# A change to a kernel

A Trainium2 kernel in raw Bass. Each change is traced through the code before it is run; then its result is given, and at the end why.

## The inputs

The reference program's inputs, by name, type and shape:

~~~text
x: float32 [32, 32, 512]
ctx_768: float32 [32, 257, 384]
mask_BxS_bk0: bool [32, 32]
L0_xattn_Wq: float32 [512, 512]
L0_xattn_Wkv: float32 [1024, 384]
L0_attn_Wq: float32 [512, 1024]
L0_attn_bq: float32 [1024]
L0_attn_Wk: float32 [512, 1024]
L0_attn_bk: float32 [1024]
L0_attn_Wv: float32 [512, 1024]
L0_attn_bv: float32 [1024]
L0_attn_Wb: float32 [512, 16]
L0_attn_bb: float32 [16]
L0_attn_Wfd: float32 [512, 16]
L0_attn_bfd: float32 [16]
L0_attn_fast_decay_bias: float32 [16]
L0_attn_Wsd: float32 [512, 16]
L0_attn_bsd: float32 [16]
L0_attn_slow_decay_bias: float32 [16]
L0_attn_Wfg: float32 [512, 16]
L0_attn_bfg: float32 [16]
L0_attn_Wsg: float32 [512, 16]
L0_attn_bsg: float32 [16]
L0_attn_Wg: float32 [512, 1024]
L0_attn_bg: float32 [1024]
L0_attn_onorm_w: float32 [64]
L0_attn_Wo: float32 [1024, 512]
L0_attn_bo: float32 [512]
L0_attn_resonance_flux: float32 []
L0_ffn_router_w: float32 [512, 8]
L0_ffn_gate_proj: float32 [8, 512, 1408]
L0_ffn_up_proj: float32 [8, 512, 1408]
L0_ffn_down_proj: float32 [8, 1408, 512]
~~~

## The kernel

This version passes the check below. Parts that the changes do not touch are left out, as marked.

~~~python
from contextlib import ExitStack, contextmanager
import concourse.bass as bass
from concourse import mybir
F32 = mybir.dt.float32
F32R = mybir.dt.float32r
U8 = mybir.dt.uint8
I32 = mybir.dt.int32
ALU = mybir.AluOpType
ACT = mybir.ActivationFunctionType
AX = mybir.AxisListType
P = 128
B, N, C = 32, 32, 512
TOK = B * N
NT = TOK // P
# ... lines 15 to 20 left out
H, DK = 16, 64
HC = H * DK // P
HALF = TOK // 2
TH = HALF // P
SG = B * H // P
BS = P // H
W = 8
NZ = 10
# ... lines 29 to 35 left out
RING = 4
# ... lines 37 to 43 left out
    def sem(name):
        made.append(nc.alloc_semaphore(name))
        return made[-1]
# ... lines 47 to 51 left out
        self.eng, self.sem, self.n, self.base = eng, sem, 0, 0
# ... lines 53 to 62 left out
def layer_norm(nc, tag, x_nat, xnT, ident, psum, row_scale=None, x_in=None, before=None, xn=None):
    with ExitStack() as ctx:
        sb = lambda name, shape: ctx.enter_context(nc.sbuf_tensor(tag + name, shape, F32))
        sem = lambda name: ctx.enter_context(nc.semaphore(tag + name))
# ... lines 67 to 121 left out
def second_norm(nc, x_nat, xnT, stats, oT, ident, psum):
    with ExitStack() as ctx:
        sb = lambda name, shape: ctx.enter_context(nc.sbuf_tensor("n2_" + name, shape, F32))
        sem = lambda name: ctx.enter_context(nc.semaphore("n2_" + name))
# ... lines 126 to 129 left out
        RING = 4
# ... lines 131 to 166 left out
def cross_attention(nc, d, ps, ident, x_nat, xnT, mask_scale, load_first_weights):
    with ExitStack() as ctx:
        sb = lambda name, shape: ctx.enter_context(nc.sbuf_tensor(name, shape, F32))
        sem = lambda name: ctx.enter_context(nc.semaphore(name))
# ... lines 171 to 176 left out
        oT = sb("oT", [P, KC, P])
# ... lines 178 to 180 left out
        sbr = lambda name, shape: ctx.enter_context(nc.sbuf_tensor(name, shape, F32R))
# ... lines 182 to 185 left out
        w_in, consts, vl_done, vl_copied, vl_out = (sem("xw_in"), sem("consts"), sem("vl_done"),
# ... lines 187 to 200 left out
        def constants(pool):
# ... lines 202 to 204 left out
            nc.gpsimd.affine_select(out=ident[:, :], in_=ident[:, :], compare_op=ALU.not_equal, fill=1.0, base=0,
                                    pattern=[[-1, P]], channel_multiplier=1).then_inc(consts, 1)
            nc.gpsimd.memset(block_mask[:, :, :], 0.0).then_inc(consts, 1)
            pool.wait_ge(consts, 3)
            for h in range(HG):
                nc.gpsimd.memset(block_mask[h * DX:(h + 1) * DX, h, :], 1.0).then_inc(consts, 1)
# ... lines 211 to 214 left out
        layer_norm(nc, "n1_", x_nat, xnT, ident, ps, row_scale=mask_scale[:, :], x_in=x_in,
                   before={"sync": load, "gpsimd": constants, "vector": mask_rows,
                           "tensor": lambda pe: pe.wait_ge(consts, 2)})
        def split_hi(act, s):
            nc.scalar.copy(ctx_hi[s][:, :, :, :], raw[:, :, :, 0:M - 1].rearrange("p a k m -> p k a m")).then_inc(hi_done, 1)
        def split_lo(s):
            nc.vector.tensor_tensor(ctx_lo[s][:, :, :, :], raw[:, :, :, 0:M - 1].rearrange("p a k m -> p k a m"),
                                    ctx_hi[s][:, :, :, :].bitcast(F32), ALU.subtract).then_inc(lo_done, 1)
        q_done, q_copied = sem("q_done"), sem("q_copied")
        with nc.Block() as block:
# ... lines 225 to 229 left out
            def _(act):
                act.wait_ge(w_in, 32)
                nc.scalar.copy(wkv_hi[:, :, :], wkv[:, :, :]).then_inc(wkv_split, 1)
# ... lines 233 to 235 left out
                nc.scalar.copy(k_last[:, :, :].rearrange("p c b -> p (c b)"), ps[6][:, 0:KC * B]).then_inc(kl_copied, 1)
            @block.tensor
            def _(pe):
                pe.wait_ge(wq_in, 16)
                for i in range(2 * KC):
                    c, hf = i % KC, i // KC
# ... lines 242 to 247 left out
                pe.wait_ge(w_in, 32)
# ... lines 249 to 257 left out
            def _(dve):
                for i in range(2 * KC):
                    c, hf = i % KC, i // KC
                    dve.wait_ge(q_done, i + 1)
                    nc.vector.tensor_copy(qT[:, c, hf * HALF:(hf + 1) * HALF], ps[i % 4]).then_inc(q_copied, 1)
                    if i == KC:
                        dve.wait_ge(wkv_split, 1)
                        nc.vector.tensor_tensor(wkv_lo[:, :, :], wkv[:, :, :], wkv_hi[:, :, :].bitcast(F32), ALU.subtract).then_inc(wkv_split, 1)
# ... lines 266 to 272 left out
def attend(nc, d, ps, ident, wkv_hi, wkv_lo, k_last, ctx_hi, ctx_lo, block_mask, qT, oT, vl_out,
           load_context, split_hi, split_lo, ctx_in, hi_done, lo_done, x_nat, stats, load_first_weights):
    with ExitStack() as ctx:
        sb = lambda name, shape: ctx.enter_context(nc.sbuf_tensor(name, shape, F32))
        sem = ctx.enter_context(cleared_semaphores(nc))
# ... lines 278 to 294 left out
        with nc.Block() as block:
# ... lines 296 to 311 left out
            def _(pe):
                def three(bank, parts, others):
                    hi, lo = parts
# ... lines 315 to 329 left out
                def values(b, j, s):
# ... lines 331 to 333 left out
                    for m in range(2):
                        three(ps[4 + m],
                              [lambda k, x=x: x[s[0]][:, k, s[1], m * P:(m + 1) * P] for x in (ctx_hi, ctx_lo)],
                              [lambda k, w=w: w[:, k, C:2 * C] for w in (wkv_hi, wkv_lo)]).then_inc(v_done, 1)
# ... lines 338 to 348 left out
                def turn(b, s, values_ahead):
                    pe.wait_ge(norm_done, b + 1)
                    for m in range(3):
                        if m > 0 and values_ahead:
                            pe.wait_ge(v_copied, (b + 1) * 2 + m)
                        if m == 2:
                            pe.transpose(ps[5][0:KC, 0:P], prob[s][:, :, M - 1], ident[:, :]).then_inc(t_done, 1)
                            break
                        rows, bank = P, [6, 4][m]
                        for c in range(KC):
                            mm = pe.transpose(ps[bank][0:rows, c * P:(c + 1) * P], prob[s][:, c, m * P:m * P + rows],
                                              ident[:, :])
                        mm.then_inc(t_done, 1)
# ... lines 362 to 402 left out
            def _(act):
                def take_values(b, s):
                    if not (isinstance(b, int) and b < 2):
                        act.wait_ge(o_done, b - 1)
                    for m in range(2):
                        act.wait_ge(v_done, b * 2 + m + 1)
                        nc.scalar.copy(val[s][:, m, :], ps[4 + m]).then_inc(v_copied, 1)
                def take_keys(j):
                    if not first(j):
                        act.wait_ge(s_done, j * 2 * KC)
                    nc.scalar.copy(kT[:, :, :, M - 1], k_last[:, :, bass.ds(j * 2, 2)].rearrange("p c a -> p a c")).then_inc(k_copied, 1)
                    for c in range(KC):
                        act.wait_ge(k_done, j * KC + c + 1)
                        nc.scalar.copy(kT[:, :, c, 0:M - 1], ps[c].rearrange("p (a m) -> p a m", a=2)).then_inc(k_copied, 1)
# ... lines 417 to 438 left out
            def _(dve):
# ... lines 440 to 457 left out
                def take_turned(b, s):
                    for m in range(2):
                        dve.wait_ge(t_done, b * 3 + m + 1)
                        nc.vector.tensor_copy(probT[s][:, m, :], ps[[6, 4][m]]).then_inc(t_copied, 1)
                    dve.wait_ge(t_done, b * 3 + 3)
                    nc.vector.tensor_tensor(probT_tail[s][:, :, :], ps[5][0:KC, 0:P][:, None, :].to_broadcast([KC, KC, P]),
                                            ident[0:KC, 0:KC][:, :, None].to_broadcast([KC, KC, P]), ALU.mult).then_inc(t_copied, 1)
# ... lines 465 to 504 left out
def project(nc, d, ps, ident, xnT, G, gt, phi, wz, rf, w_k, bias, wk_in):
    with ExitStack() as ctx:
        sb = lambda name, shape: ctx.enter_context(nc.sbuf_tensor(name, shape, F32))
        sem = lambda name: ctx.enter_context(nc.semaphore(name))
# ... lines 509 to 517 left out
        v_row = [sb(f"v_row{s}", [P, H * DK]) for s in range(2)]
# ... lines 519 to 523 left out
        w_in = [wk_in] + [sem(f"pw_in{n}") for n in "qvg"]
        zeroed, consts, bias_done = sem("g_zeroed"), sem("p_consts"), sem("g_bias_done")
# ... lines 526 to 536 left out
        with nc.Block() as block:
            @block.sync
            def _(sp):
                sp.dma_start(w[1][:, :, :], d["Wq"].rearrange("(k p) n -> p k n", p=P)).then_inc(w_in[1], 16)
                for g, name in enumerate(("b", "fd", "sd", "fg", "sg")):
                    sp.dma_start(w_gates[:, :, g * H:(g + 1) * H],
                                 d["W" + name].rearrange("(k p) h -> p k h", p=P)).then_inc(w_in[3], 16)
                    sp.dma_start(g_bias[g * H:(g + 1) * H, :], d["b" + name]).then_inc(w_in[3], 16)
                sp.wait_ge(zeroed, 1)
                sp.dma_start(g_bias2[H:2 * H, :], d["fast_decay_bias"]).then_inc(w_in[3], 16)
                sp.dma_start(g_bias2[2 * H:3 * H, :], d["slow_decay_bias"]).then_inc(w_in[3], 16)
                sp.dma_start(w[2][:, :, :], d["Wv"].rearrange("(k p) n -> p k n", p=P)).then_inc(w_in[2], 16)
                sp.dma_start(rf[:, :], d["rf"].to_broadcast([P, 1])).then_inc(rf_in, 16)
                for q in range(SG):
                    for t in (2 * q, 2 * q + 1):
# ... lines 552 to 557 left out
                        sp.dma_start(d["v_rows"][t * P:(t + 1) * P, :], v_row[t % 2][:, :]).then_inc(v_out[t % 2], 16)
# ... lines 559 to 561 left out
                    sp.dma_start(d["gates"][0:NG * H, cols], gates[:, :]).then_inc(gates_out, 16)
                    sp.dma_start(d["gates"][NG * H:(NG + 1) * H, cols], qq[:, :]).then_inc(gates_out, 16)
# ... lines 564 to 566 left out
                    for i in range(BS):
                        b = q * BS + i
                        rows = slice(i * H, (i + 1) * H)
                        sp.dma_start(G[rows, q, :, :, :].rearrange("h i e n -> h i (e n)"),
                                     d["gram"][b * N:(b + 1) * N, :].rearrange("i (h e) -> h i e", h=H)).then_inc(loaded[q], 16)
                        sp.dma_start(gt[rows, q, :, :],
                                     d["gates"].rearrange("(g h) t -> h g t", h=H)[:, :, b * N:(b + 1) * N]).then_inc(loaded[q], 16)
# ... lines 574 to 576 left out
            def _(pool):
                nc.gpsimd.memset(g_bias2[:, :], 0.0).then_inc(zeroed, 1)
                nc.gpsimd.memset(head_cols[:, :, :], 0.0).then_inc(consts, 1)
                pool.wait_ge(consts, 1)
                for c in range(HC):
                    for a in range(2):
                        nc.gpsimd.memset(head_cols[a * DK:(a + 1) * DK, c, 2 * c + a:2 * c + a + 1], 1.0).then_inc(consts, 1)
                pool.wait_ge(consts, 1 + 2 * HC)
# ... lines 585 to 593 left out
            def _(pe):
                def sum_squares(q, c):
                    if q == 0 and c == 0:
                        pe.wait_ge(consts, 1 + 2 * HC)
                    if q and c == 0:
                        pe.wait_ge(qq_used, q)
                    pe.wait_ge(sq_done, q * HC + c + 1)
                    pe.matmul(ps[6][0:H, 0:QT], head_cols[:, c, :], q_sq[c % 2][:, :],
                              start=(c == 0), stop=(c == HC - 1)).then_inc(qq_mm, 1)
                for q in range(SG):
                    cols = slice(q * QT, (q + 1) * QT)
                    n = q * JOBS
                    for part in (0, 1, 3, 2):
                        if q == 0:
                            pe.wait_ge(w_in[part], [64, 16, 16, 16 * (2 * NG + 2)][part])
# ... lines 609 to 626 left out
                    for t in (2 * q, 2 * q + 1):
                        tc = tile_cols(t)
                        for j in range(PAIRS):
# ... lines 630 to 634 left out
                            if j < 4:
                                for i in range(2):
                                    for a in range(2):
                                        rows = slice(a * DK, (a + 1) * DK)
                                        mm = pe.matmul(bank[a][:, i * 2 * P:(i + 1) * 2 * P], kqT[rows, 2 * j + i, 0, tc],
                                                       kqT[rows, 2 * j + i, :, tc], start=True, stop=True)
                            elif j < 6:
                                for i in range(4):
                                    for a in range(2):
                                        rows, c = slice(a * DK, (a + 1) * DK), (j - 4) * 4 + i
                                        mm = pe.matmul(bank[a][:, i * P:(i + 1) * P], vT[rows, c, tc], vT[rows, c, tc],
                                                       start=True, stop=True)
                            else:
                                for c in range(HC):
                                    mm = pe.transpose(bank[c // 4][:, (c % 4) * P:(c % 4 + 1) * P], vT[:, c, tc], ident[:, :])
                            mm.then_inc(pair_done, 1)
            def take_pair(eng, copy, a, t, j):
# ... lines 652 to 657 left out
                if j == 6:
                    if t >= 2:
                        eng.wait_ge(v_out[t % 2], 16 * (t // 2))
                    copy(v_row[t % 2][:, a * 512:(a + 1) * 512], bank).then_inc(used, 1)
                    return
                for b in range(BT):
# ... lines 664 to 670 left out
                    ins = copy(dst, src)
                ins.then_inc(used, 1)
            @block.scalar
            def _(act):
# ... lines 675 to 677 left out
                for q in range(SG):
# ... lines 679 to 681 left out
                    for part in (0, 1, 3, 2):
                        if part == 3 and q:
                            roots(q - 1)
                        for c in range(HC if part < 3 else 1):
                            act.wait_ge(pj_done, n + 1)
                            if part == 3:
# ... lines 688 to 690 left out
                                nc.scalar.activation(gates[:, :], ps[PJ_BANK[n % 3]][0:NG * H, 0:QT], ACT.Sigmoid,
# ... lines 692 to 696 left out
                            if part == 1:
                                act.wait_ge(pj_used, n + 1)
                                if q * HC + c >= 2:
                                    act.wait_ge(qq_mm, q * HC + c - 1)
                                nc.scalar.activation(q_sq[c % 2][:, :], kqT[:, c, 1, :], ACT.Square).then_inc(sq_done, 1)
                            n += 1
                    for t in (2 * q, 2 * q + 1):
                        for j in range(PAIRS):
                            take_pair(act, nc.scalar.copy, 1, t, j)
                roots(SG - 1)
            @block.vector
            def _(dve):
# ... lines 709 to 735 left out
                def diag(g, e):
                    flat = G[:, g, :, :, :].rearrange("p i e n -> p (i e n)")
                    return flat[:, e * N:e * N + (N - 1) * (3 * N + 1) + 1:3 * N + 1]
                def prepare(g):
# ... lines 740 to 744 left out
                    for x in range(0, N, W):
                        tt(bk[:, x:x + W, 0:x + W], G[:, g, x:x + W, 0, 0:x + W], bc(bk2[:, x:x + W, None], [W, x + W]), ALU.mult)
# ... lines 747 to 749 left out
                    link(tt(tmp[:, :], beta, kap[:, :], ALU.subtract))
# ... lines 751 to 762 left out
                    for x in range(0, N, W):
                        vv = G[:, g, x:x + W, 2, x:x + W]
                        tt(vv, vv, half_low[:, :, :], ALU.mult)
                    link(tt(wz[:, g, :, :, :], bc(cf[:, :, None, :], [N, 3, NZ]), bc(mix[:, None, :, :], [N, 3, NZ]), ALU.mult))
                def solve(g, steps):
                    ready = [None, None]
                    for i in steps:
                        parts = []
                        for e, lo, at in ((1, i, 0), (0, i + 1, N * N // 4)):
                            size = i * (N - lo)
                            if size:
                                parts.append((e, lo, prod[:, at:at + size].rearrange("p (j t) -> p j t", j=i)))
                        made = {}
                        for e, lo, part in parts:
                            if ready[e]:
                                need(ready[e])
                            made[e] = mark(tt(part, bc(bk[:, i, 0:i][:, :, None], [i, N - lo]), bc(G[:, g, i, e, lo:N][:, None, :], [i, N - lo]), ALU.mult))
                        for e, lo, part in parts:
                            need(made[e])
                            ready[e] = mark(tt(G[:, g, 0:i, e, lo:N], G[:, g, 0:i, e, lo:N], part, ALU.subtract))
                    need(max(r for r in ready if r))
                first, rest = range(N - 1, SPLIT, -1), range(SPLIT, 0, -1)
                dve.wait_ge(w_in[3], 16 * (2 * NG + 2))
                tt(g_bias[:, :], g_bias[:, :], g_bias2[:, :], ALU.add).then_inc(bias_done, 1)
                mixing()
                for q in range(SG):
# ... lines 789 to 795 left out
                    dve.wait_ge(qq_mm, (q + 1) * HC)
                    if q:
                        dve.wait_ge(gates_out, 32 * q)
                    nc.vector.tensor_copy(qq[:, :], ps[6][0:H, 0:QT]).then_inc(qq_used, 1)
# ... lines 800 to 806 left out
def recurrence(nc, d, ps, xnT, G, gt, phi, wz, rf, gate, wg, wo_in):
    with ExitStack() as ctx:
        sb = lambda name, shape: ctx.enter_context(nc.sbuf_tensor(name, shape, F32))
        sem = lambda name: ctx.enter_context(nc.semaphore(name))
        bg, ones = sb("bg_row", [1, HC, P]), sb("ones_row", [1, P])
        outw = sb("r_outw", [P, SG, N, N])
        blank = outw[:, 0, 0:C // N, :].rearrange("p j t -> p (j t)")
        prod = sb("r_prod", [P, PROD])
        z, zz, n2 = sb("r_z", [P, NZ, SG]), sb("r_zz", [P, SG, 3, NZ]), sb("r_n2", [P, 3, SG])
        pr, vp = [sb(f"r_pr{i}", [P, 2, SG, N]) for i in range(2)], sb("r_vp", [P, 2, SG, N])
        zr, sc = sb("r_zr", [P, 4, SG]), sb("r_sc", [P, 6, SG])
        dots = sb("r_dots", [P, 2, 2, SG, N])
        psi = [sb(f"r_psi{i}", [P, 2, SG, N]) for i in range(PSI)]
        cap = [sb(f"r_cap{i}", [P, 2, SG]) for i in range(PSI)]
        nm, root = sb("r_nm", [P, 2, SG]), sb("r_root", [P, 2, SG])
# ... lines 822 to 828 stand in the diff
            return ap.to_broadcast([P] + shape)
        with nc.Block() as block:
            @block.sync
            def _(sp):
                sp.dma_start(wg[:, :, :], d["Wg"].rearrange("(k p) n -> p k n", p=P)).then_inc(g_in, 16)
                for c in range(HC):
                    sp.dma_start(bg[:, c, :], d["bg"].rearrange("p c -> c p")[c:c + 1, :],
                                 allow_slow_non_contiguous=True).then_inc(g_in, 16)
                sp.wait_ge(zeroed, 4)
                sp.dma_start(d["x_slots"].rearrange("(s p) c -> p s c", p=P),
                             blank[:, None, :].to_broadcast([P, TILES, C])).then_inc(blank_out, 16)
                sp.dma_start(d["y_slots"][(TILES - 1) * P:TILES * P, :], blank).then_inc(blank_out, 16)
                sp.wait_ge(blank_out, 32)
                sp.wait_ge(g_done, 2 * NT)
                sp.dma_start(wg[:, :, :].rearrange("p k n -> p (k n)").rearrange("p (c n) -> p c n", c=HC),
                             d["Wo"].rearrange("(c p) n -> p c n", p=P)).then_inc(wo_in, 16)
                sp.wait_ge(out_done, N * POOL_STEPS)
# ... lines 846 to 851 stand in the diff
                nc.gpsimd.memset(z[:, NZ - 1:NZ, :], 1.0).then_inc(zeroed, 1)
                nc.gpsimd.memset(ones[:, :], 1.0).then_inc(zeroed, 1)
                nc.gpsimd.memset(outw[:, :, :, :], 0.0).then_inc(zeroed, 1)
                pool.wait_ge(zeroed, 4)
# ... lines 856 to 861 stand in the diff
                    pool.wait_ge(out_done, n + 1)
                    nc.gpsimd.tensor_tensor(outs[:, :, :, 0:m], psi[u][:, :, :, 0:m], bc(cg[:, :, :, None], [2, SG, m]),
                                            ALU.mult).then_inc(out_done, 1)
                    pool.wait_ge(out_done, n + 2)
                    nc.gpsimd.tensor_tensor(outsum[:, :, 0:m], outs[:, 0, :, 0:m], outs[:, 1, :, 0:m], ALU.add).then_inc(out_done, 1)
                    pool.wait_ge(out_done, n + 3)
                    nc.gpsimd.tensor_tensor(outw[:, :, 0:m, t], outsum[:, :, 0:m], G[:, :, 0:m, 1, t], ALU.mult).then_inc(out_done, 1)
            @block.tensor
            def _(pe):
                pe.wait_ge(g_in, 16 * (HC + 1))
                pe.wait_ge(zeroed, 3)
                for n in range(2 * NT):
                    t, hf = n // 2, n % 2
                    if n >= 8:
                        pe.wait_ge(g_used, n - 7)
                    for k in range(KC):
                        pe.matmul(ps[n % 8], xnT[:, k, t * P:(t + 1) * P], wg[:, k, hf * 512:(hf + 1) * 512], start=(k == 0), stop=False)
                    pe.matmul(ps[n % 8], ones[:, :], bg[:, hf * 4:(hf + 1) * 4, :].rearrange("o c p -> o (c p)"),
                              start=False, stop=True).then_inc(g_done, 1)
            @block.scalar
            def _(act):
                for t in range(N):
# ... lines 884 to 886 left out
                    if 0 <= n < 2 * NT:
                        act.wait_ge(g_done, n + 1)
                        nc.scalar.copy(gate[:, n // 2, (n % 2) * 8:(n % 2 + 1) * 8, :].rearrange("p h k -> p (h k)"), ps[n % 8]).then_inc(g_used, 1)
                act.wait_ge(g_used, 2 * NT)
                for t in range(NT):
                    rows = gate[:, t, :, :].rearrange("p h k -> p (h k)")
                    nc.scalar.activation(rows, rows, ACT.Silu)
            @block.vector
            def _(dve):
# ... lines 896 to 907 left out
                def weights(t):
                    return mark(tt(pr[t % 2][:, :, :, 0:t], psi[(t - 1) % PSI][:, :, :, 0:t], bc(G[:, None, :, 0:t, 0, t], [2, SG, t]), ALU.mult))
# ... lines 910 to 912 left out
                for t in range(N):
                    u, m, nxt = t % PSI, t + 1, t + 1
                    rows, parts, at = [], [], 0
                    if nxt < N:
                        need(pr_ready)
                        rows = [(x, min(x + W, nxt + 1), min(x + W, nxt)) for x in range(0, nxt + 1, W)]
                        for lo, hi, cols in rows:
                            size = 2 * SG * (hi - lo) * cols
                            parts.append(prod[:, at:at + size].rearrange("p (a s i j) -> p a s i j", a=2, s=SG, i=hi - lo))
                            at += size
                    def products(x, a):
                        if x < len(rows):
                            lo, hi, cols = rows[x]
                            ins = tt(parts[x][:, a], G[:, :, lo:hi, 2, 0:cols], bc(pr[nxt % 2][:, a, :, None, 0:cols], [SG, hi - lo, cols]), ALU.mult)
                            return mark(ins)
                    def sums(x):
                        if x < len(rows):
                            lo, hi, cols = rows[x]
                            need(made[x])
                            return mark(red(vp[:, :, :, lo:hi].rearrange("p a s i -> p (a s) i"),
# ... lines 933 to 977 left out
                        dots_ready = mark(tt(dots[:, a, :, :, 0:nxt], vp[:, :, :, 0:nxt], bc(pr[nxt % 2][:, a, None, :, 0:nxt], [2, SG, nxt]), ALU.mult))
                    need(phi_ready)
                    psi_done = spread_states(nxt)
                    need(pairs)
                    tt(z[:, 0:2, :], vp[:, :, :, nxt], sc[:, 0:2, :], ALU.mult)
                    tt(z[:, 6:8, :], n2[:, 0:2, :], sc[:, 2:4, :], ALU.mult)
                    z_ready = mark(tt(z[:, 8:9, :], n2[:, 2:3, :], sc[:, 5:6, :], ALU.mult))
# ... lines 985 to 1002 stand in the diff
        W_IN = 16 * 3
        O_BANK, T_BANK, Y_BANK = 0, 4, 6
# ... lines 1005 to 1011 stand in the diff
                        sp.wait_ge(o_done, t - 1)
                    for i in range(BT):
                        b = t * BT + i
                        sp.dma_start(outw[s][i * N:(i + 1) * N, :, i * N:(i + 1) * N],
                                     d["outw"][b * H:(b + 1) * H, :].rearrange("h (j t) -> j h t", j=N)).then_inc(t_in[s], 16)
                    sp.dma_start(v_row[s][:, :, :].rearrange("p h k -> p (h k)"), d["v_rows"][t * P:(t + 1) * P, :]).then_inc(t_in[s], 16)
                    if t == 0:
                        for a in range(2):
                            sp.dma_start(w_norm[a * DK:(a + 1) * DK, :], d["onorm_w"]).then_inc(w_in, 16)
                        sp.dma_start(bo[:, :], d["bo"].to_broadcast([P, C])).then_inc(w_in, 16)
# ... lines 1022 to 1029 stand in the diff
                    s = t % 2
                    pe.wait_ge(t_in[s], 16 * (BT + 1) * (t // 2 + 1))
                    if t >= 2:
                        pe.wait_ge(o_squared, 2 * (t - 1))
                        pe.wait_ge(o_gated, 2 * (t - 1))
                    for h in range(H):
# ... lines 1036 to 1062 stand in the diff
            @block.scalar
            def _(act):
                def square(t):
                    act.wait_ge(o_done, t + 1)
                    if t:
                        act.wait_ge(ss_done, t)
# ... lines 1069 to 1123 stand in the diff
            nc.sbuf_tensor("r_phi", [P, 2, SG, N], F32) as phi, nc.sbuf_tensor("r_wz", [P, SG, N, 3, NZ], F32) as wz, \
            nc.sbuf_tensor("r_rf", [P, 1], F32) as rf, nc.semaphore("wo_in") as wo_in:
# ... lines 1126 to 1132 stand in the diff
def route(nc, d, ps, xnT, weight, slot, slot_f, slot_w, tile_expert, column, hot):
    with ExitStack() as ctx:
        sb = lambda name, shape: ctx.enter_context(nc.sbuf_tensor(name, shape, F32))
        sem = lambda name: ctx.enter_context(nc.semaphore(name))
        router = sb("router", [P, KC, E])
        order = sb("order", [P, E])
        before_m, ones_m = sb("before_m", [P, P]), sb("ones_m", [P, P])
        lower8, steps, tile_no = sb("lower8", [P, E, E]), sb("steps", [P, NT]), sb("tile_no", [P, TILES])
# ... lines 1141 to 1144 left out
        spread, earlier, count = sb("spread", [P, NT, E, NT]), sb("earlier", [P, NT, E]), sb("count", [P, E])
# ... lines 1146 to 1150 left out
        w_in, consts, scored, own, shifted, exp_done = sem("rt_in"), sem("rt_consts"), sem("scored"), sem("rt_own"), sem("shifted"), sem("rt_exp")
# ... lines 1152 to 1154 left out
        with nc.Block() as block:
            @block.sync
            def _(sp):
                sp.dma_start(router[:, :, :], d["router_w"].rearrange("(k p) e -> p k e", p=P)).then_inc(w_in, 16)
            @block.gpsimd
            def _(pool):
                nc.gpsimd.memset(ones_m[:, :], 1.0).then_inc(consts, 1)
                nc.gpsimd.memset(lower8[:, :, :], 0.0).then_inc(consts, 1)
                pool.wait_ge(consts, 2)
                nc.gpsimd.affine_select(out=before_m[:, :], in_=ones_m[:, :], compare_op=ALU.is_gt, fill=0.0, base=0,
                                        pattern=[[1, P]], channel_multiplier=-1).then_inc(consts, 1)
                nc.gpsimd.memset(changed[:, 0:1], 1.0).then_inc(consts, 1)
                for x in range(E):
                    nc.gpsimd.memset(order[:, x:x + 1], float(E - x)).then_inc(consts, 1)
                for x in range(NT):
                    nc.gpsimd.memset(steps[:, x:x + 1], float(x * P)).then_inc(consts, 1)
                for x in range(1, E):
                    nc.gpsimd.memset(lower8[:, x, 0:x], 1.0).then_inc(consts, 1)
                for x in range(TILES):
                    nc.gpsimd.memset(tile_no[:, x:x + 1], float(x)).then_inc(consts, 1)
            @block.tensor
            def _(pe):
                pe.wait_ge(consts, N_CONSTS)
                pe.matmul(ps[3][:, 0:P], ones_m[:, :], before_m[:, :], start=True, stop=True).then_inc(numbered, 1)
                pe.wait_ge(w_in, 16)
                for t in range(NT):
                    for k in range(KC):
                        mm = pe.matmul(ps[0][:, t * E:(t + 1) * E], xnT[:, k, t * P:(t + 1) * P], router[:, k, :],
# ... lines 1183 to 1193 left out
            def _(dve):
# ... lines 1195 to 1199 left out
                dve.wait_ge(consts, N_CONSTS)
                link(nc.vector.tensor_copy(s[:, :, :], ps[0][:, 0:NT * E].rearrange("p (t e) -> p t e", e=E)))
                link(nc.vector.tensor_copy(left[:, :, :], s[:, :, :]))
                for rank in range(2):
                    top = tops[rank]
                    link(red(best[:, :], left[:, :, :], AX.X, ALU.max))
                    if rank == 0:
                        tt(e[:, :, :], s[:, :, :], wide(best), ALU.subtract).then_inc(shifted, 1)
# ... lines 1208 to 1249 left out
def experts(nc, d, ps, ident, x_nat, xn3, slot, slot_f, slot_w, tile_expert, column, hot, out):
    with ExitStack() as ctx:
        sb = lambda name, shape, dt=F32: ctx.enter_context(nc.sbuf_tensor(name, shape, dt))
        sem = lambda name: ctx.enter_context(nc.semaphore(name))
        w_gu, w_d = sb("w_gu", [P, KC, 2, F]), sb("w_d", [P, FC, C])
        xs = [sb(f"xs{i}", [P, C]) for i in range(3)]
# ... lines 1256 to 1260 left out
        y = [sb(f"y{i}", [P, C]) for i in range(2)]
# ... lines 1262 to 1272 left out
        GU_BANK, H_BANK, X_BANK, Y_BANK = 0, 3, 5, 6
# ... lines 1274 to 1276 left out
        with nc.Block() as block:
            @block.sync
            def _(sp):
# ... lines 1280 to 1311 left out
                for t in range(NT):
                    sp.wait_ge(f_added, t + 1)
                    sp.dma_start(out.rearrange("b n c -> (b n) c")[t * P:(t + 1) * P, :], x_nat[:, t, :]).then_inc(stored, 16)
                sp.wait_ge(stored, 16 * NT)
            @block.tensor
            def _(pe):
# ... lines 1318 to 1337 left out
                def gate_up(n):
# ... lines 1339 to 1345 left out
                    for k in range(KC):
                        hi, lo = gh[n % RING][:, k, :, 0:bw], gl[n % RING][:, k, :, 0:bw]
# ... lines 1348 to 1390 left out
            def _(act):
                def take_x(s):
                    act.wait_ge(x_turned, s + 1)
                    nc.scalar.copy(xh[s % 2][:, :, :].rearrange("p k n -> p (k n)"), ps[X_BANK]).then_inc(xh_done, 1)
                def store_y(s):
# ... lines 1396 to 1398 left out
                    nc.scalar.copy(y[s % 2][:, :], ps[Y_BANK + s % 2]).then_inc(y_ready, 1)
# ... lines 1400 to 1415 left out
                for n in range(STEPS + 2):
# ... lines 1417 to 1436 left out
                    if n in (STEPS - 3, STEPS - 1):
                        x = (n - STEPS + 3) // 2
                        act.wait_ge(p_turned, x + 1)
                        nc.scalar.copy(placeT[:, 4 * x:4 * x + 4, :].rearrange("p t n -> p (t n)"), ps[X_BANK]).then_inc(p_copied, 1)
# ... lines 1441 to 1459 left out
            def _(dve):
                def split_x(s):
                    dve.wait_ge(xh_done, s + 1)
                    nc.vector.tensor_tensor(xl[s % 2][:, :, :].rearrange("p k n -> p (k n)"), ps[X_BANK],
                                            xh[s % 2][:, :, :].rearrange("p k n -> p (k n)").bitcast(F32),
                                            ALU.subtract).then_inc(xl_done, 1)
                def split_gate_up(n):
# ... lines 1467 to 1470 left out
                    nc.vector.tensor_tensor(gl[n % RING][:, :, :, 0:bw].rearrange("p k a f -> p (k a) f"),
                                            w_gu[:, :, :, b * BLK:b * BLK + bw].rearrange("p k a f -> p (k a) f"),
                                            gh[n % RING][:, :, :, 0:bw].rearrange("p k a f -> p (k a) f").bitcast(F32),
                                            ALU.subtract).then_inc(gl_done, 1)
# ... lines 1475 to 1510 left out
                for t in range(NT):
                    dve.wait_ge(f_done, t + 1)
                    nc.vector.tensor_tensor(x_nat[:, t, :], x_nat[:, t, :], ps[t % 6], ALU.add).then_inc(f_added, 1)
def perceiver_layer(nc, d, out):
    with ExitStack() as ctx:
        sb = lambda name, shape, dt=F32: ctx.enter_context(nc.sbuf_tensor(name, shape, dt))
        ps = [ctx.enter_context(nc.psum_tensor(f"bank{i}", [P, 512], F32))[:, :] for i in range(8)]
        ident = sb("ident", [P, P])
        x_nat = sb("x_nat", [P, NT, C])
# ... lines 1520 to 1525 left out
        with nc.sbuf_tensor("xnT", [P, KC, TOK], F32) as xnT, nc.sbuf_tensor("w_kg", [P, KC, H * DK], F32) as w_kg, \
                nc.sbuf_tensor("p_bias", [P, 3, HC], F32) as bias, nc.semaphore("pw_ink") as wk_in:
# ... lines 1528 to 1533 left out
        with nc.sbuf_tensor("xn3", [P, NT, C], F32) as xn3, nc.sbuf_tensor("hot", [P, NT, P], F32) as hot:
            with nc.sbuf_tensor("xnT3", [P, KC, TOK], F32) as xnT:
# ... lines 1536 to 1565 left out
    for name, shape in SCRATCH.items():
# ... lines 1567 to 1571 left out
~~~

## The check

Each version is built for the chip and then run in the instruction-level simulator with its race detector on. The run must end, and the outputs must be finite and agree with the reference within bounds. A version can fail by a data race, a semaphore race, a deadlock, NaN or inf, wrong values, a read of memory that it has not written, or a refusal by the build. The simulator fills memory that was never written with NaN and refuses most reads of bytes that still belong to an earlier tile.

## Change 1, to the kernel above

~~~diff
--- before.py
+++ after.py
@@ -822,7 +822,7 @@
         cg, outs, outsum = sb("r_cg", [P, 2, SG]), sb("r_outs", [P, 2, SG, N]), sb("r_outsum", [P, SG, N])
         own, zeroed, psi_ready, out_done, stored = sem("r_own2"), sem("r_zeroed"), sem("r_psir"), sem("r_outd"), sem("r_stored")
         nm_ready, root_ready, blank_out = sem("r_nmr"), sem("r_rootr"), sem("r_blank_out")
-        g_in, g_done, g_used = sem("g_in"), sem("g_done"), sem("g_used")
+        g_in, g_done, g_used, blocks_zero = sem("g_in"), sem("g_done"), sem("g_used"), sem("blocks_zero")
         POOL_STEPS = 4
         LATE = 8
         def bc(ap, shape):
@@ -846,6 +846,7 @@
                 for s in range(SG):
                     sp.dma_start(d["outw"][s * P:(s + 1) * P, :], outw[:, s, :, :].rearrange("p j t -> p (j t)")).then_inc(stored, 16)
                 sp.wait_ge(stored, 16 * SG)
+                sp.wait_ge(blocks_zero, 1)
             @block.gpsimd
             def _(pool):
                 nc.gpsimd.memset(z[:, 0:NZ - 1, :], 0.0).then_inc(zeroed, 1)
@@ -856,6 +857,9 @@
                 pool.wait_ge(blank_out, 32)
                 for t in range(N):
                     u, m, n = t % PSI, t + 1, t * POOL_STEPS
+                    if t == N - 3:
+                        pool.wait_ge(g_done, 2 * NT)
+                        nc.gpsimd.memset(xnT[:, :, :], 0.0).then_inc(blocks_zero, 1)
                     pool.wait_ge(psi_ready, t + 1)
                     nc.gpsimd.tensor_tensor(cg[:, :, :], cap[u][:, :, :], gt[:, :, 3:5, t].rearrange("p s e -> p e s"),
                                             ALU.mult).then_inc(out_done, 1)
@@ -985,18 +989,21 @@
                     if nxt + 1 < N:
                         need(psi_done)
                         pr_ready = weights(nxt + 1)
-def outputs(nc, d, ps, ident, x_nat, gate, wo, wo_in):
+def outputs(nc, d, ps, ident, x_nat, gate, wo, wo_in, outw, spare):
     with ExitStack() as ctx:
         sb = lambda name, shape: ctx.enter_context(nc.sbuf_tensor(name, shape, F32))
         sem = lambda name: ctx.enter_context(nc.semaphore(name))
         w_norm, bo, eps = sb("w_norm", [P, 1]), sb("bo", [P, C]), sb("o_eps", [P, 1])
-        outw, v_row = [sb(f"o_outw{s}", [P, H, P]) for s in range(2)], [sb(f"o_v{s}", [P, H, DK]) for s in range(2)]
-        o_sq = sb("o_sq", [P, H, DK])
-        o_g = [sb(f"o_g{s}", [P, H, DK]) for s in range(2)]
-        oT = [sb(f"o_gT{s}", [P, HC, P]) for s in range(2)]
+        v_row = [sb(f"o_v{s}", [P, H, DK]) for s in range(2)]
+        o_sq = spare[:, 0:H * DK].rearrange("p (h k) -> p h k", h=H)
+        o_g = [spare[:, (s + 1) * H * DK:(s + 2) * H * DK].rearrange("p (h k) -> p h k", h=H) for s in range(2)]
+        sbr = lambda name, shape: ctx.enter_context(nc.sbuf_tensor(name, shape, F32R))
+        wo_hi, wo_lo = sbr("wo_hi", [P, HC, C]), sbr("wo_lo", [P, HC, C])
+        oT_hi, oT_lo = ([sbr(f"o_gT_{n}{s}", [P, HC, P]) for s in range(2)] for n in ("hi", "lo"))
+        wo_split, oT_low = sem("wo_split"), sem("oT_low")
         ss, rms, inv = sb("o_ss", [P, H]), sb("o_rms", [P, H]), [sb(f"o_inv{s}", [P, H]) for s in range(2)]
         w_in, t_in = sem("ow_in"), [sem(f"ot_in{s}") for s in range(2)]
-        consts, blocks_zero, x_bias = sem("o_consts"), sem("blocks_zero"), sem("x_bias")
+        consts, x_bias = sem("o_consts"), sem("x_bias")
         o_done, o_squared, o_gated, ss_done, rms_done, inv_done, normed = (
             sem("oo_done"), sem("o_squared"), sem("o_gated"), sem("ss_done"), sem("rms_done"), sem("oinv_done"), sem("normed"))
         turned, oT_done, y_done, y_used = sem("o_turned"), sem("oT_done"), sem("y_done"), sem("y_used")
@@ -1005,7 +1012,6 @@
         with nc.Block() as block:
             @block.sync
             def _(sp):
-                sp.wait_ge(blocks_zero, 2)
                 for t in range(NT):
                     s = t % 2
                     if t >= 2:
@@ -1022,8 +1028,6 @@
             @block.gpsimd
             def _(pool):
                 nc.gpsimd.memset(eps[:, :], EPS).then_inc(consts, 1)
-                for s in range(2):
-                    nc.gpsimd.memset(outw[s][:, :, :], 0.0).then_inc(blocks_zero, 1)
             @block.tensor
             def _(pe):
                 def mix(t):
@@ -1036,27 +1040,32 @@
                         mm = pe.matmul(ps[O_BANK + 2 * s + h // 8][:, (h % 8) * DK:(h % 8 + 1) * DK], outw[s][:, h, :],
                                        v_row[s][:, h, :], start=True, stop=True)
                     mm.then_inc(o_done, 1)
-                def project_out(t):
+                def turn(t):
                     s = t % 2
                     pe.wait_ge(normed, t + 1)
                     if t:
-                        pe.wait_ge(oT_done, 2 * t)
+                        pe.wait_ge(oT_low, 2 * t)
                     for c in range(HC):
                         mm = pe.transpose(ps[T_BANK + c // 4][:, (c % 4) * P:(c % 4 + 1) * P],
                                           o_g[s][:, 2 * c:2 * c + 2, :].rearrange("p h k -> p (h k)"), ident[:, :])
                         if c % 4 == 3:
                             mm.then_inc(turned, 1)
+                def project_out(t):
+                    s = t % 2
                     if t == 0:
-                        pe.wait_ge(wo_in, 16)
+                        pe.wait_ge(wo_split, 2)
                     if t >= 2:
                         pe.wait_ge(y_used, t - 1)
                     for c in range(HC):
                         if c % 4 == 0:
-                            pe.wait_ge(oT_done, 2 * t + c // 4 + 1)
-                        mm = pe.matmul(ps[Y_BANK + s], oT[s][:, c, :], wo[:, c, :], start=(c == 0), stop=(c == HC - 1))
+                            pe.wait_ge(oT_low, 2 * t + c // 4 + 1)
+                        pe.matmul(ps[Y_BANK + s], oT_hi[s][:, c, :], wo_hi[:, c, :], start=(c == 0), stop=False)
+                        pe.matmul(ps[Y_BANK + s], oT_hi[s][:, c, :], wo_lo[:, c, :], start=False, stop=False)
+                        mm = pe.matmul(ps[Y_BANK + s], oT_lo[s][:, c, :], wo_hi[:, c, :], start=False, stop=(c == HC - 1))
                     mm.then_inc(y_done, 1)
                 mix(0)
                 for t in range(NT):
+                    turn(t)
                     if t + 1 < NT:
                         mix(t + 1)
                     project_out(t)
@@ -1069,55 +1078,66 @@
                     for hf in range(2):
                         nc.scalar.activation(o_sq[:, hf * 8:(hf + 1) * 8, :].rearrange("p h k -> p (h k)"),
                                              ps[O_BANK + 2 * (t % 2) + hf], ACT.Square).then_inc(o_squared, 1)
+                act.wait_ge(wo_in, 16)
+                nc.scalar.copy(wo_hi[:, :, :], wo).then_inc(wo_split, 1)
                 act.wait_ge(consts, 1)
+                act.wait_ge(w_in, W_IN)
                 def take_turned(t):
-                    if t == 0:
-                        act.wait_ge(w_in, W_IN)
                     if t >= 2:
                         act.wait_ge(y_done, t - 1)
                     for x in range(2):
                         act.wait_ge(turned, 2 * t + x + 1)
-                        nc.scalar.activation(oT[t % 2][:, 4 * x:4 * x + 4, :].rearrange("p c n -> p (c n)"), ps[T_BANK + x], ACT.Copy,
+                        nc.scalar.activation(oT_hi[t % 2][:, 4 * x:4 * x + 4, :].rearrange("p c n -> p (c n)"), ps[T_BANK + x], ACT.Copy,
                                              scale=w_norm[:, 0:1]).then_inc(oT_done, 1)
                 for t in range(NT):
                     square(t)
-                    if t:
-                        take_turned(t - 1)
                     act.wait_ge(ss_done, t + 1)
                     if t:
                         act.wait_ge(inv_done, t)
                     nc.scalar.activation(rms[:, :], ss[:, :], ACT.Sqrt, scale=1.0 / DK, bias=eps[:, 0:1]).then_inc(rms_done, 1)
-                take_turned(NT - 1)
+                    take_turned(t)
             @block.vector
             def _(dve):
-                dve.wait_ge(w_in, W_IN)
-                for t in range(NT):
+                def split_turned(t):
+                    if t >= 2:
+                        dve.wait_ge(y_done, t - 1)
+                    for x in range(2):
+                        dve.wait_ge(oT_done, 2 * t + x + 1)
+                        nc.vector.scalar_tensor_tensor(oT_lo[t % 2][:, 4 * x:4 * x + 4, :].rearrange("p c n -> p (c n)"), ps[T_BANK + x],
+                                                       w_norm[:, 0:1], oT_hi[t % 2][:, 4 * x:4 * x + 4, :].rearrange("p c n -> p (c n)").bitcast(F32),
+                                                       ALU.mult, ALU.subtract).then_inc(oT_low, 1)
+                def add_bias(t):
                     nc.vector.tensor_tensor(x_nat[:, t, :], x_nat[:, t, :], bo[:, :], ALU.add).then_inc(x_bias, 1)
                 def add(t):
                     dve.wait_ge(y_done, t + 1)
                     dve.wait_ge(x_bias, t + 1)
                     nc.vector.tensor_tensor(x_nat[:, t, :], x_nat[:, t, :], ps[Y_BANK + t % 2], ALU.add).then_inc(y_used, 1)
+                dve.wait_ge(wo_split, 1)
+                nc.vector.tensor_tensor(wo_lo[:, :, :], wo, wo_hi[:, :, :].bitcast(F32), ALU.subtract).then_inc(wo_split, 1)
+                dve.wait_ge(w_in, W_IN)
                 for t in range(NT):
                     s = t % 2
                     dve.wait_ge(o_done, t + 1)
                     if t >= 2:
                         dve.wait_ge(turned, 2 * (t - 1))
                     for hf in range(2):
-                        dve.wait_ge(o_squared, 2 * t + hf + 1)
                         nc.vector.tensor_tensor(o_g[s][:, hf * 8:(hf + 1) * 8, :],
                                                 ps[O_BANK + 2 * s + hf].rearrange("p (h k) -> p h k", k=DK),
                                                 gate[:, t, hf * 8:(hf + 1) * 8, :], ALU.mult).then_inc(o_gated, 1)
+                    dve.wait_ge(o_squared, 2 * t + 2)
                     if t:
                         dve.wait_ge(rms_done, t)
                     nc.vector.tensor_reduce(ss[:, :], o_sq[:, :, :], AX.X, ALU.add).then_inc(ss_done, 1)
-                    if t:
-                        add(t - 1)
+                    add_bias(t)
                     dve.wait_ge(rms_done, t + 1)
                     nc.vector.reciprocal(inv[s][:, :], rms[:, :]).then_inc(inv_done, 1)
                     dve.wait_ge(inv_done, t + 1)
                     dve.wait_ge(o_gated, 2 * (t + 1))
                     nc.vector.tensor_tensor(o_g[s][:, :, :], o_g[s][:, :, :], inv[s][:, :, None].to_broadcast([P, H, DK]),
                                             ALU.mult).then_inc(normed, 1)
+                    if t:
+                        add(t - 1)
+                    split_turned(t)
                 add(NT - 1)
 def delta_rule(nc, d, ps, ident, x_nat, xnT, w_k, bias, wk_in):
     with nc.sbuf_tensor("r_gram", [P, SG, N, 3, N], F32) as G, nc.sbuf_tensor("r_gates", [P, SG, NG + 1, N], F32) as gt, \
@@ -1126,7 +1146,9 @@
         project(nc, d, ps, ident, xnT, G, gt, phi, wz, rf, w_k, bias, wk_in)
         with nc.sbuf_tensor("o_gate", [P, NT, H, DK], F32) as gate:
             recurrence(nc, d, ps, xnT, G, gt, phi, wz, rf, gate, w_k, wo_in)
-            outputs(nc, d, ps, ident, x_nat, gate, w_k[:, :, :].rearrange("p k n -> p (k n)").rearrange("p (c n) -> p c n", c=HC), wo_in)
+            outputs(nc, d, ps, ident, x_nat, gate, w_k[:, :, :].rearrange("p k n -> p (k n)").rearrange("p (c n) -> p c n", c=HC), wo_in,
+                    [xnT[:, 2 * s:2 * s + 2, :].rearrange("p k n -> p (k n)").rearrange("p (h n) -> p h n", h=H) for s in range(2)],
+                    G[:, :, :, :, :].rearrange("p s i e n -> p (s i e n)"))
 SCRATCH = {"v_last": (B, C), "gram": (TOK, H * 3 * N), "gates": ((NG + 1) * H, TOK),
            "outw": (B * H, N * N), "v_rows": (TOK, H * DK),
            "x_slots": (TILES * P, C), "y_slots": (TILES * P, C)}
~~~

### Trace

Step 1. Hunks in order.
- `recurrence`: new semaphore `blocks_zero`.
- Sync waits `blocks_zero >= 1` at the block's end.
- GpSimd at `t == N - 3` waits `g_done >= 2 * NT` (16), then memsets `xnT`.
- `outputs`: `outw` comes from `xnT`; `o_sq` and `o_g` are views of G; new F32R tensors `wo_hi`, `wo_lo`, `oT_hi`, `oT_lo`; semaphores `wo_split`, `oT_low`.
- Sync drops the `blocks_zero, 2` wait and GpSimd its two memsets.
- TensorE: `turn` is split from `project_out`; three products per c into Y banks 6 and 7.
- ScalarE: copy to `wo_hi`; `take_turned(t)` in the same trip; reads T banks 4 and 5.
- VectorE: `split_turned`, `add_bias`, the `wo_lo` subtract; the `o_squared` wait moves below the gating loop.
- `delta_rule`: passes the views.

Step 2. View shapes. B*H/P gives SG = 4, TOK = 1024, NT = 8, KC = 4, HC = 8. `xnT[:, 2 * s:2 * s + 2, :]` is 2*1024 = 2048 elements, equal to H*P = 16*128, contiguous. G holds 4*32*3*32 = 12288 elements; `o_sq` takes 0..1023, `o_g[0]` 1024..2047 and `o_g[1]` 2048..3071. They are disjoint and in bounds.

Step 3. Does the memset of `xnT` meet a reader? In `recurrence`, the printed readers are `pe.matmul(ps[n % 8], xnT[...` for n = 0..15. Each n ends with `.then_inc(g_done, 1)` on its last matmul, so 16 means all reads are complete. The pool waits for exactly 16. Can that wait hang? TensorE needs `g_used >= n - 7`, at most 8 for n = 15. ScalarE's formula for n is left out, but the old sync stream already waited for `g_done` 16, and ScalarE later waits `g_used` 16. With `LATE = 8` and n = t - 8, eight copies would be done by t = 15, far before t = 29, though that formula is not printed. The pool's lag at t = 29 could hold VectorE only through ring reuse of `psi`, while g_done depends on much earlier copies. No cycle is seen.

Step 4. Who zeroes `outw` before its DMA blocks? The memset increments `blocks_zero`, and sync executes `sp.wait_ge(blocks_zero, 1)` before leaving the block. The loads `outw[s][i * N:(i + 1) * N, :, i * N:(i + 1) * N]` are issued by sync as well, so they follow that completion. They write diagonal blocks only, and later trips rewrite the same blocks, so the zeros elsewhere survive.

Step 5. G's last readers: the pool's `outw` product ends at `out_done` N * POOL_STEPS, which sync waits for. VectorE's accesses end inside the recurrence block, and the first write to `o_g` is VectorE's in the next block. ScalarE's first `o_sq` write follows `o_done` 1, which needs loads sync issued after leaving that block; the state stored in `outw` also depends on VectorE's last step. Closed, given the block's end.

Step 6. Space per partition: G 49152, gt (NG = 5) 3072, phi 1024, wz 15360, rf 4, xnT 16384, w_kg 16384, bias 96, gate 32768, x_nat 16384, ident 512: 151140. In `outputs`: v_row 8192, wo_hi and wo_lo 32768, four oT 16384, bo 2048, ss, rms and two inv 256, w_norm and eps 8: 59656. The sum is 210796. The Trainium skill gives about 208 KiB usable; about 2,000 bytes remain. Lines 1520 to 1525 are left out; the routing tables they may hold cannot be summed, so a small risk stays.

Step 7. `wo` split. `act.wait_ge(wo_in, 16)` precedes the copy; VectorE waits `wo_split` 1, which only ScalarE's copy can supply, then increments to 2; TensorE waits 2. The order is fixed. `scalar_tensor_tensor` has one PSUM tensor, a [P,1] scalar and one SBUF tensor, so it respects the limit of one PSUM tensor input. Its result is ps*w - oT_hi, written to F32R in SBUF. Each product pairs F32R with F32R; hi*hi + hi*lo + lo*hi omits only lo*lo. `start` is set at c = 0 in the first product only, `stop` at c = 7 in the last.

Step 8. T and oT reuse. t = 0: `turned` 1, 2, then `oT_done` 1, 2, then `oT_low` 1, 2. `turn(1)` waits `oT_low` 2, after both readers of banks 4 and 5. ScalarE on bank 5 while VectorE reads bank 4 is a different bank; each bank passes through `oT_done`. t = 2: `take_turned` waits `y_done` 1, so project 0 has read `oT_hi[0]`, and it had waited for `oT_low` 2, so VectorE's read is over too. At t = 7 the waits are `y_done` 6 and `oT_done` 15, 16. Closed.

Step 9. Cycle hunt. TensorE: mix0, turn0 (normed 1), mix1, project0 (oT_low 1, 2). VectorE trip 0: gate, reduce, reciprocal, norm, then split after ScalarE's `take_turned(0)`, which needs turn0. Trip 1: VectorE norms, then `add(0)` waits `y_done` 1 from project0. TensorE turn1 needs normed 2, issued before that add. mix2 needs 2 squares and 2 gatings. project2 needs `y_used` 1 from add(0). Trip 7: mix is skipped; project7 needs `y_used` 6; the final `add(7)` needs `y_done` 8. No loop closes.

Step 10. Small buffers. `ss`: reduce(t) waits `rms_done` t. `rms`: Sqrt waits `inv_done` t. `o_sq`: square waits `ss_done` t, and the reduce waits `o_squared` 2t+2. `o_g[s]` rewrite waits `turned` 2(t-1). `x_nat`: add waits `x_bias` t+1. All hold.

Step 11. Removed wait: does gating now meet the squares? Both engines read `ps[O_BANK + 2 * s + hf]` once `o_done` is t+1, and no line orders them within the bank. Nothing is written, so values do not race; mix(t+2) waits for both counts. Yet the skill's PSUM page says ScalarE-read against VectorE-read on one bank and quadrant raises a collision on silicon. For t = 1, ScalarE starts Square hf 0 while VectorE finishes the split of bank 5, so a brief overlap is possible rather than certain. Whether the simulator reports two reads is not stated. This stays open as the chief danger.

Step 12. Weighing. The riskiest new write, zeroing `xnT`, is closed by `pool.wait_ge(g_done, 2 * NT)` and `sp.wait_ge(blocks_zero, 1)`. Remaining doubts are the unordered read pair of banks 0 to 3 and the margin of about 2,000 bytes. Data order, counts and arithmetic all hold, so the forecast is a pass, with a bank conflict as the first alternative.

Verdict before the run: it passes the check (chance of passing: 68 in 100).

### Result

The version failed with a data race.

~~~text
PsumBankConflict: PSUM bank conflict (core 0): Activation READ(bank0) and the earlier DVE READ(bank0) both use PSUM bank 0, partitions 0-31, and nothing orders them: the earlier instruction is DVE instruction #2111 and engine Activation is only synchronized with DVE instructions through #2109.
Prior Instruction I-7637 : DVE TensorTensor wait:S[oo_done]>=1 out=[dt.float32@r_gram_set+1024:[[12288, 128], [1, 512]]] in=[dt.float32@bank0_set:[[512, 128], [1, 512]], dt.float32@o_gate_set:[[8192, 128], [1, 512]]] op=AluOpType.mult  update:S[o_gated]++1
Current Instruction I-7540 : ACT Activation wait:S[oo_done]>=1 out=[dt.float32@r_gram_set:[[12288, 128], [1, 512]]] in=[dt.float32@bank0_set:[[512, 128], [1, 512]], 0, 1, 0] func=ActivationFunctionType.Square  update:S[o_squared]++1
~~~

## Trying a fix

Step 11 found this fault: both bank 0 reads, Activation I-7540 and DVE I-7637 (#2111), wait only for `oo_done` 1, and Activation is synchronized with DVE through #2109. The gating must wait for the matching square again, one `o_squared` count per half, as before the change.

~~~diff
--- before.py
+++ after.py
@@ -1122,8 +1122,8 @@
                         dve.wait_ge(turned, 2 * (t - 1))
                     for hf in range(2):
+                        dve.wait_ge(o_squared, 2 * t + hf + 1)
                         nc.vector.tensor_tensor(o_g[s][:, hf * 8:(hf + 1) * 8, :],
                                                 ps[O_BANK + 2 * s + hf].rearrange("p (h k) -> p h k", k=DK),
                                                 gate[:, t, hf * 8:(hf + 1) * 8, :], ALU.mult).then_inc(o_gated, 1)
-                    dve.wait_ge(o_squared, 2 * t + 2)
                     if t:
                         dve.wait_ge(rms_done, t)
~~~

Each gating now follows the square of its own bank, and the `hf` 1 wait still covers the reduce with count 2t+2. `square(t)` needs `ss_done` t and `take_turned(t - 1)`, neither behind the new wait, so no cycle forms. Banks 4 to 7 are ordered by `turned`, `oT_done`, `oT_low`, `y_done` and `y_used`. A second fault hidden by this one, perhaps numeric or in the reused `xnT` and G, is the remaining risk. Chance of passing: 88 in 100.

The patched version passed the check.

The run confirms the order restored on `o_squared`; the patched version was not run on a chip. The patch cures the fault: each square now completes before the multiply reads its bank. It gives up the change's later place for that wait, and with it the overlap of the two reads of one bank; the multiply of one half may still overlap the square of the other.

## Why change 1 failed

The Trainium skill's PSUM page decides the case: two different engines may not access one bank and 32-partition quadrant at once, reads included. Before the change, `dve.wait_ge(o_squared, 2 * t + hf + 1)` stood in the `hf` loop and kept the reads apart. On a chip, the page reports `PSUM_COLLISION`, status 1004 and mostly wrong data for colliding ScalarE and VectorE reads; here both wait for the same `o_done` value.

The trace in hindsight. Step 11 reached the pair and the rule, then left it open: "Whether the simulator reports two reads is not stated." The check names a data race as a failure, and the PSUM page counts read against read as a collision, so the unordered pair should have decided the verdict. The step called overlap "possible rather than certain", but the report is of missing order and needs no certain overlap. "Nothing is written, so values do not race" is false comfort, since the page says that colliding reads mostly return wrong data. Step 12 named a bank conflict as the first alternative, yet still forecast a pass.

Step 10 counted `o_squared` 2t+2 correctly for `o_sq`, but in the failing version that wait comes after the multiplies. Step 5 leans on the block's end and on `o_done` for the order around G; the patched version keeps those lines and passes. Step 6 left about 2,000 bytes and a small doubt about left-out lines; the patched version keeps that layout, so the space doubt was no fault.

To carry over. When a wait moves past a PSUM read, list every access by another engine to the same bank and quadrant that the remaining waits no longer order against that read. Two reads of one bank and quadrant by different engines with no order between them are already a conflict.
